# Whole kernel: two-order Chebyshev graph layer with residual and layer norm, software-pipelined by batch pair with a masked graph-attention layer, residual and layer norm, in raw Bass with hand-written semaphores

A Trainium2 kernel in raw Bass, reviewed for correctness before it was run.

## The reference

~~~python
import numpy as np
import jax
import jax.numpy as jnp
def _softmax(x, axis=-1):
    return jax.nn.softmax(x, axis=axis)
def _gelu(x):
    return jax.nn.gelu(x, approximate=True)
def _silu(x):
    return jax.nn.silu(x)
def _sigmoid(x):
    return jax.nn.sigmoid(x)
def _layernorm(x, axis=-1, eps=1e-05):
    m = jnp.mean(x, axis=axis, keepdims=True)
    v = jnp.var(x, axis=axis, keepdims=True)
    return (x - m) / jnp.sqrt(v + eps)
def _scatter_add(tgt, idx, src, axis=0):
    return tgt.at[idx].add(src)
def _segment_sum(src, seg, n):
    return jax.ops.segment_sum(src, seg, n)
kernel_name = 'mk_adj_resnorm_d2_adj_r2_614c04'
def setup_inputs(seed: int=0):
    np.random.seed(seed)
    _w = jnp.asarray
    def _rec_inputs():
        import jax
        import jax.numpy as jnp
        _gk = jax.random.key(seed)
        x = 7.22e-05 + 1 * jax.random.normal(jax.random.fold_in(_gk, 1), (8, 1024, 128), jnp.float32)
        _a = jax.random.bernoulli(jax.random.fold_in(_gk, 2), 0.00195312, (1024, 1024))
        _a = jnp.logical_or(_a, jnp.swapaxes(_a, -1, -2))
        _a = jnp.logical_or(_a, jnp.eye(1024, dtype=bool))
        _af = _a.astype(jnp.float32)
        _af = _af * jax.random.uniform(jax.random.fold_in(_gk, 3), (1024, 1024), jnp.float32, 0.05, 0.000976562)
        adj = _af
        return (x, adj)
    x, adj = _rec_inputs()
    def _L0_gnn_setup():
        import jax, jax.numpy as jnp
        import numpy as np
        B, N, F_IN, F_OUT, ORDERS = (32, 1024, 128, 128, 2)
        NUM_MATRICES = 2 * ORDERS + 1
        def _cheb_hops(x0, A, orders):
            hops = []
            x1 = jnp.einsum('bnf,nw->bwf', x0, A)
            hops.append(x1)
            xk_1, xk_2 = (x1, x0)
            for _ in range(2, orders + 1):
                x2 = 2.0 * jnp.einsum('bnf,nw->bwf', xk_1, A) - xk_2
                hops.append(x2)
                xk_1, xk_2 = (x2, xk_1)
            return hops
        key = jax.random.key(seed)
        k1, k2, k3, k4, k5 = jax.random.split(key, 5)
        X = jax.random.normal(k1, (B, N, F_IN), dtype=jnp.float32)
        A1 = jax.random.uniform(k2, (N, N), dtype=jnp.float32) * (2.0 / N)
        A2 = jax.random.uniform(k3, (N, N), dtype=jnp.float32) * (2.0 / N)
        stdv = 1.0 / np.sqrt(F_OUT)
        Theta1 = jax.random.uniform(k4, (F_IN * NUM_MATRICES, F_OUT), dtype=jnp.float32, minval=-stdv, maxval=stdv)
        bias = jax.random.uniform(k5, (F_OUT,), dtype=jnp.float32, minval=-stdv, maxval=stdv)
        return {'X': X, 'A1': A1, 'A2': A2, 'Theta1': Theta1, 'bias': bias}
    _L0_gnn_all = _L0_gnn_setup()
    _L0_gnn_in = {k: v for k, v in _L0_gnn_all.items() if k in ('Theta1', 'bias')}
    del _L0_gnn_all
    def _L1_gnn_setup():
        import jax, jax.numpy as jnp
        import numpy as np
        _NEG_INF = -1000000000.0
        ALPHA = 0.2
        key = jax.random.key(seed)
        k0, k1, k2, k3, k4 = jax.random.split(key, 5)
        B, N, F_IN, F_OUT = (8, 1024, 128, 128)
        x = jax.random.normal(k0, (B, N, F_IN), dtype=jnp.float32)
        adj = (jax.random.uniform(k1, (N, N)) < 0.02).astype(jnp.float32)
        W = jax.random.normal(k2, (F_IN, F_OUT), dtype=jnp.float32) * (1.0 / np.sqrt(F_IN))
        bound = float(np.sqrt(6.0 / (F_OUT + 1)))
        a_src = jax.random.uniform(k3, (F_OUT, 1), minval=-bound, maxval=bound, dtype=jnp.float32)
        a_dst = jax.random.uniform(k4, (F_OUT, 1), minval=-bound, maxval=bound, dtype=jnp.float32)
        return {'x': x, 'adj': adj, 'W': W, 'a_src': a_src, 'a_dst': a_dst}
    _L1_gnn_all = _L1_gnn_setup()
    _L1_gnn_in = {k: v for k, v in _L1_gnn_all.items() if k in ('W', 'a_src', 'a_dst')}
    del _L1_gnn_all
    return {'x': x, 'adj': adj, 'L0_gnn_Theta1': _L0_gnn_in['Theta1'], 'L0_gnn_bias': _L0_gnn_in['bias'], 'L1_gnn_W': _L1_gnn_in['W'], 'L1_gnn_a_src': _L1_gnn_in['a_src'], 'L1_gnn_a_dst': _L1_gnn_in['a_dst']}
def reference(x, adj, L0_gnn_Theta1, L0_gnn_bias, L1_gnn_W, L1_gnn_a_src, L1_gnn_a_dst):
    import jax
    import jax.numpy as jnp
    def _L0_gnn_ref(X, A1, A2, Theta1, bias):
        import jax, jax.numpy as jnp
        import numpy as np
        B, N, F_IN, F_OUT, ORDERS = (32, 1024, 128, 128, 2)
        NUM_MATRICES = 2 * ORDERS + 1
        def _cheb_hops(x0, A, orders):
            hops = []
            x1 = jnp.einsum('bnf,nw->bwf', x0, A)
            hops.append(x1)
            xk_1, xk_2 = (x1, x0)
            for _ in range(2, orders + 1):
                x2 = 2.0 * jnp.einsum('bnf,nw->bwf', xk_1, A) - xk_2
                hops.append(x2)
                xk_1, xk_2 = (x2, xk_1)
            return hops
        xs = [X] + _cheb_hops(X, A1, ORDERS) + _cheb_hops(X, A2, ORDERS)
        x = jnp.stack(xs, axis=2)
        b, n = (X.shape[0], X.shape[1])
        x = x.reshape(b, n, -1)
        out = jax.nn.relu(x @ Theta1 + bias)
        return out
    def _L1_gnn_ref(x, adj, W, a_src, a_dst):
        import jax, jax.numpy as jnp
        import numpy as np
        _NEG_INF = -1000000000.0
        ALPHA = 0.2
        h = jnp.einsum('bnf,fo->bno', x, W)
        N = h.shape[1]
        e_src = (h @ a_src)[..., 0]
        e_dst = (h @ a_dst)[..., 0]
        e = jax.nn.leaky_relu(e_src[:, :, None] + e_dst[:, None, :], negative_slope=ALPHA)
        adj_loops = jnp.clip(adj + jnp.eye(N, dtype=adj.dtype), 0.0, None)
        e = jnp.where(adj_loops[None, :, :] == 0, _NEG_INF, e)
        attn = jax.nn.softmax(e, axis=-1)
        attn = jnp.nan_to_num(attn, nan=0.0, posinf=0.0, neginf=0.0)
        h_prime = jnp.einsum('bij,bjo->bio', attn, h)
        return jax.nn.elu(h_prime)
    x = _layernorm(x + _L0_gnn_ref(x, adj, adj, L0_gnn_Theta1, L0_gnn_bias), axis=-1)
    x = _layernorm(x + _L1_gnn_ref(x, adj, L1_gnn_W, L1_gnn_a_src, L1_gnn_a_dst), axis=-1)
    return x
_drawn_inputs = setup_inputs
def setup_inputs(seed=0):
    import zlib
    import numpy as np
    out = dict(_drawn_inputs(seed))
    spreads = {}
    factors = {}
    for name, (base, spread) in spreads.items():
        noise = np.random.default_rng([zlib.crc32(name.encode()), seed]).standard_normal(out[name].shape)
        drawn = base * np.exp(spread * noise) if base else spread * noise
        out[name] = jnp.asarray(drawn.astype(out[name].dtype))
    for name, factor in factors.items():
        out[name] = (out[name] * factor).astype(out[name].dtype)
    return out
~~~

## The kernel

A first version; none has passed the check yet.

The kernel runs the eight batches as four pairs. Layer 0 of pair t overlaps layer 1 of pair t-1 inside one Fori body, with a prologue pass and an epilogue pass. The Chebyshev sum is folded into two hops by adjᵀ with combined theta blocks, each hop done as three float32r products of high and low parts. Attention builds transposed probabilities from row vectors A and B, takes the row maximum through a masked max of e_dst, and gets the softmax denominator from a ones column next to h.

~~~python
from contextlib import ExitStack
import concourse.bass as bass
from concourse import mybir
F32, F32R, BF16, U8 = mybir.dt.float32, mybir.dt.float32r, mybir.dt.bfloat16, mybir.dt.uint8
ALU = mybir.AluOpType
ACT = mybir.ActivationFunctionType
P = 128
B, N, F = 8, 1024, 128
K = N // P
PAIR = 2
GROUPS = B // PAIR
SLOTS = 2 * K
STEPS = PAIR * K
RING = 8
HB, MB = 2, 3
BANK = 512
HW = F + 3
PVW = F + 1
PV_PER_BANK = BANK // PVW
PV_BANKS = -(-K // PV_PER_BANK)
ALPHA, EPS, MASKED = 0.2, 1e-5, -1e30
XT_TILE, D_TILE, JUNK_TILE = 3, 5, 7
MAXES = {0: (0, range(0, 2)), 1: (0, range(2, 4)), 2: (0, range(4, 6)), 3: (0, range(6, 8)),
         4: (1, range(0, 4)), 5: (1, range(4, 8))}
STEPS_IN = {5: [0], 6: [1, 2], 7: [3, 4], 8: [5, 6], 9: [7], 10: [8], 11: [9, 10],
            12: [11, 12], 13: [13], 14: [14], 15: [15]}
EPI_SLOT = 10
class Signal:
    def __init__(self, sem, per, first, unit=1):
        self.sem, self.per, self.first, self.unit = sem, per, first, unit
    def level(self, t, i):
        return (t - self.first) * (self.per * self.unit) + (i + 1) * self.unit
def wait(eng, signal, t, i, up=None):
    level = signal.level(t, i)
    if up is not None:
        if not isinstance(level, int):
            register = eng.alloc_register()
            eng.reg_mov(register, level)
            level = register
        eng.wait_ge(up, 1)
    eng.wait_ge(signal.sem, level)
    if up is not None and not isinstance(level, int):
        eng.free_register(level)
def chebyshev_then_attention(nc, x, xt, adj, adjt, theta, bias, w, wt, a_src, a_dst, ident_in, out):
    with ExitStack() as ctx:
        def sb(name, shape, dt=F32):
            return ctx.enter_context(nc.sbuf_tensor(name, shape, dt))
        def sem(name):
            return ctx.enter_context(nc.semaphore(name))
        a_hi = sb("a_hi", [P, K, N], F32R)
        a_lo = sb("a_lo", [P, K, N], F32R)
        neg = sb("neg", [P, K, N], BF16)
        mask_t = sb("mask_t", [P, K, N], U8)
        y_hi = sb("y_hi", [P, K, PAIR * F], F32R)
        y_lo = sb("y_lo", [P, K, PAIR * F], F32R)
        z_hi = sb("z_hi", [P, K, PAIR * F], F32R)
        z_lo = sb("z_lo", [P, K, PAIR * F], F32R)
        xt_sb = sb("xt_sb", [P, K, PAIR, P])
        xn = sb("xn", [P, PAIR, K, F])
        xres = sb("xres", [P, PAIR, K, F])
        haug = sb("haug", [P, PAIR, K, HW])
        rows_ab = sb("rows_ab", [P, PAIR, 2, N])
        ring = sb("ring", [P, RING, N])
        ident = sb("ident", [P, P])
        t24 = sb("t24", [P, F])
        t13 = sb("t13", [P, F])
        t0 = sb("t0", [P, F])
        w_aug = sb("w_aug", [P, F + 2])
        ones = sb("ones", [P, P], F32R)
        bias_r = sb("bias_r", [P, PAIR * F], F32R)
        minus_half = sb("minus_half", [P, 2 * K])
        stats1 = sb("stats1", [P, PAIR, 6])
        mv1 = sb("mv1", [P, K, PAIR, 2])
        rstd1 = sb("rstd1", [P, K, PAIR])
        stats2 = sb("stats2", [P, K, 6])
        mv2 = sb("mv2", [P, K, 2])
        rstd2 = sb("rstd2", [P, K])
        d_col = sb("d_col", [P, PAIR, K])
        d02 = sb("d02", [P, PAIR, K])
        dmax = sb("dmax", [P, K])
        logit = sb("logit", [P, K])
        m_col = sb("m_col", [P, K])
        ab_col = sb("ab_col", [P, PAIR, 2, K])
        rsum = sb("rsum", [P, PAIR, K])
        hop_ps = ctx.enter_context(nc.psum_tensor("hop_ps", [P, HB, BANK], F32))
        misc_ps = ctx.enter_context(nc.psum_tensor("misc_ps", [P, MB, BANK], F32))
        pv_ps = ctx.enter_context(nc.psum_tensor("pv_ps", [P, PV_BANKS, BANK], F32))
        d_row = nc.dram_tensor("d_row", [PAIR, P, K], F32, kind="Internal").ap()
        ab_row = nc.dram_tensor("ab_row", [PAIR, P, 2, K], F32, kind="Internal").ap()
        consts_in, theta_in = sem("consts_in"), sem("theta_in")
        a_in = [sem(f"a_in{k}") for k in range(K)]
        at_in = [sem(f"at_in{k}") for k in range(K)]
        a_hi_done, a_lo_done, neg_done, mask_done = sem("a_hi_done"), sem("a_lo_done"), sem("neg_done"), sem("mask_done")
        theta_done, wa_mm, w_done, half_done, bias_done, dve_setup = (
            sem("theta_done"), sem("wa_mm"), sem("w_done"), sem("half_done"), sem("bias_done"), sem("dve_setup"))
        xt_in = [Signal(sem(f"xt_in{c}"), 1, 0, 16) for c in range(K)]
        x_in = Signal(sem("x_in"), 1, 0, 16)
        y_mm, y_hi_done, y_lo_done = (Signal(sem(s), K, 0) for s in ("y_mm", "y_hi_done", "y_lo_done"))
        hop_mm = Signal(sem("hop_mm"), SLOTS, 0)
        z_hi_done, z_lo_done = (Signal(sem(s), K, 0) for s in ("z_hi_done", "z_lo_done"))
        x1_done, bn1_done, mv1_done, eps1_done, rstd1_done, xn_done = (
            Signal(sem(s), K, 0) for s in ("x1_done", "bn1_done", "mv1_done", "eps1_done", "rstd1_done", "xn_done"))
        tr_mm, xt_ev, h_mm, h_ev = (Signal(sem(s), K, 1) for s in ("tr_mm", "xt_ev", "h_mm", "h_ev"))
        xres_in = Signal(sem("xres_in"), PAIR, 1, 16)
        d_ready, ab_ready = (Signal(sem(s), PAIR, 1) for s in ("d_ready", "ab_ready"))
        d_out, ab_out = (Signal(sem(s), PAIR, 1, 16) for s in ("d_out", "ab_out"))
        d_in = [Signal(sem(f"d_in{b}"), 1, 1, 16) for b in range(PAIR)]
        ab_in = [Signal(sem(f"ab_in{b}"), 1, 1, 16) for b in range(PAIR)]
        max_done, logit_done, m_done = Signal(sem("max_done"), STEPS, 1), Signal(sem("logit_done"), PAIR, 1), Signal(sem("m_done"), PAIR, 1)
        t2_done, z_done, exp_done, p_done, pv_mm = (
            Signal(sem(s), STEPS, 1) for s in ("t2_done", "z_done", "exp_done", "p_done", "pv_mm"))
        rsum_done, elu_done, w_sum, y_done, bn2_done, mv2_done, eps2_done, rstd2_done, out_done = (
            Signal(sem(s), PAIR, 1) for s in
            ("rsum_done", "elu_done", "w_sum", "y_done", "bn2_done", "mv2_done", "eps2_done", "rstd2_done", "out_done"))
        out_stored = Signal(sem("out_stored"), PAIR, 1, 16)
        def passes(eng, one_pass):
            one_pass(0, True, False)
            with eng.Fori(1, GROUPS) as t:
                one_pass(t, True, True)
            one_pass(GROUPS, False, True)
        def misc_free(eng, t, pos, layer0_only):
            prev = pos - MB
            if prev < 0:
                wait(eng, y_lo_done, t - 1, prev + K)
            elif prev < K:
                wait(eng, xt_ev, t, prev)
            elif prev < 2 * K:
                if not layer0_only:
                    wait(eng, h_ev, t, prev - K)
            else:
                wait(eng, y_lo_done, t, prev - 2 * K)
        block = ctx.enter_context(nc.Block())
        @block.sync
        def _(sp):
            for dst, src in ((ident[:], ident_in), (w_aug[:, 0:F], w)):
                sp.dma_start(dst, src).then_inc(consts_in, 16)
            sp.dma_start(xres[:, 1, 0, :], wt).then_inc(consts_in, 16)
            sp.dma_start(xres[:, 1, 1, 0:1], a_src).then_inc(consts_in, 16)
            sp.dma_start(xres[:, 1, 1, 1:2], a_dst).then_inc(consts_in, 16)
            sp.dma_start(xres[0:1, 1, 2, :], bias).then_inc(consts_in, 16)
            sp.dma_start(xres[1:2, 1, 2, :], bias).then_inc(consts_in, 16)
            for k in range(1, K, 2):
                sp.dma_start(ring[:, k, :], adj[:, k, :]).then_inc(a_in[k], 16)
            sp.dma_start(xn[:], x[0]).then_inc(x_in.sem, 16)
            for k in range(K):
                sp.wait_ge(a_hi_done, k + 1)
                sp.wait_ge(a_lo_done, k + 1)
                sp.wait_ge(neg_done, k + 1)
                sp.dma_start(ring[:, k, :], adjt[:, k, :]).then_inc(at_in[k], 16)
            def one_pass(t, layer0, layer1):
                if not layer1:
                    return
                wait(sp, xn_done, t - 1, K - 1)
                for b in range(PAIR):
                    sp.dma_start(xres[:, b], xn[:, b]).then_inc(xres_in.sem, 16)
                if layer0:
                    wait(sp, xres_in, t, PAIR - 1, theta_done)
                    wait(sp, tr_mm, t, K - 1)
                    sp.dma_start(xn[:], x[t]).then_inc(x_in.sem, 16)
                for b in range(PAIR):
                    wait(sp, d_ready, t, b)
                    sp.dma_start(d_row[b], d_col[:, b, :]).then_inc(d_out.sem, 16)
                    wait(sp, d_out, t, b)
                    sp.dma_start(ring[:, D_TILE + b, :],
                                 d_row[b].rearrange("(o p) k -> o (p k)", o=1).broadcast_to([P, N])).then_inc(d_in[b].sem, 16)
                for b in range(PAIR):
                    wait(sp, ab_ready, t, b)
                    sp.dma_start(ab_row[b], ab_col[:, b]).then_inc(ab_out.sem, 16)
                    wait(sp, ab_out, t, b)
                    sp.dma_start(rows_ab[:, b].rearrange("p a n -> p (a n)"),
                                 ab_row[b].rearrange("(o p) a k -> o (p a k)", o=1).broadcast_to([P, 2 * N])
                                 ).then_inc(ab_in[b].sem, 16)
                wait(sp, out_stored, t, PAIR - 1, theta_done)
            passes(sp, one_pass)
        @block.gpsimd
        def _(pool):
            nc.gpsimd.memset(minus_half[:], -0.5).then_inc(half_done, 1)
            pool.wait_ge(half_done, 1)
            def rstd1_of(t, c):
                wait(pool, mv1_done, t, c, half_done)
                nc.gpsimd.tensor_scalar(rstd1[:, c, :], mv1[:, c, :, 1], EPS, 1.0, ALU.add, ALU.mult).then_inc(eps1_done.sem, 1)
                wait(pool, eps1_done, t, c)
                nc.gpsimd.tensor_tensor(rstd1[:, c, :], rstd1[:, c, :], minus_half[:, 0:PAIR], ALU.pow).then_inc(rstd1_done.sem, 1)
            def rstd2_of(t, b):
                wait(pool, mv2_done, t, b, half_done)
                nc.gpsimd.tensor_scalar(rstd2[:], mv2[:, :, 1], EPS, 1.0, ALU.add, ALU.mult).then_inc(eps2_done.sem, 1)
                wait(pool, eps2_done, t, b)
                nc.gpsimd.tensor_tensor(rstd2[:], rstd2[:], minus_half[:, 0:K], ALU.pow).then_inc(rstd2_done.sem, 1)
            def store(t, b):
                wait(pool, out_done, t, b, half_done)
                pool.dma_start(out[t - 1][:, b], xres[:, b]).then_inc(out_stored.sem, 16)
            def one_pass(t, layer0, layer1):
                for slot in range(SLOTS):
                    if layer0 and slot >= K:
                        rstd1_of(t, slot - K)
                    if layer1 and slot == EPI_SLOT:
                        rstd2_of(t, 0)
                    if layer1 and slot == EPI_SLOT + 1:
                        store(t, 0)
                if layer1:
                    rstd2_of(t, 1)
                    store(t, 1)
            passes(pool, one_pass)
        @block.scalar
        def _(act):
            act.dma_start(xres[:, 0, 0:5, :], theta).then_inc(theta_in, 16)
            for c in range(K):
                act.dma_start(xt_sb[:, c], xt[0][:, c]).then_inc(xt_in[c].sem, 16)
            for k in range(0, K, 2):
                act.dma_start(ring[:, k, :], adj[:, k, :]).then_inc(a_in[k], 16)
            act.wait_ge(wa_mm, 1)
            nc.scalar.copy(w_aug[:, F:F + 2], misc_ps[:, 0, 0:2]).then_inc(w_done, 1)
            for k in range(K):
                act.wait_ge(a_in[k], 16)
                nc.scalar.copy(a_hi[:, k, :], ring[:, k, :]).then_inc(a_hi_done, 1)
            def copy_y_hi(t, c):
                wait(act, y_mm, t, c)
                if not (isinstance(t, int) and t == 0):
                    wait(act, hop_mm, t - 1, K - 1)
                nc.scalar.copy(y_hi[:, c, :], misc_ps[:, (2 * K + c) % MB, 0:PAIR * F]).then_inc(y_hi_done.sem, 1)
            def copy_z_hi(t, c):
                wait(act, hop_mm, t, c)
                if not (isinstance(t, int) and t == 0):
                    wait(act, hop_mm, t - 1, SLOTS - 1)
                nc.scalar.copy(z_hi[:, c, :], hop_ps[:, c % HB, 0:PAIR * F]).then_inc(z_hi_done.sem, 1)
            def second_branch(t, s):
                b, k = divmod(s, K)
                if k == 0:
                    wait(act, ab_in[b], t, 0)
                if s == 0:
                    wait(act, max_done, t, STEPS - 1)
                if s >= RING:
                    wait(act, pv_mm, t, s - RING)
                nc.scalar.activation(ring[:, s % RING, :].rearrange("p (k q) -> p k q", k=K),
                                     rows_ab[:, b].rearrange("p a n -> p (a n)").rearrange("p (q a k) -> p a k q", a=2, k=K)[:, 1],
                                     ACT.Identity, bias=d02[:, b, k:k + 1], scale=1.0).then_inc(t2_done.sem, 1)
            def exp(t, s):
                wait(act, z_done, t, s)
                nc.scalar.activation(ring[:, s % RING, :], ring[:, s % RING, :], ACT.Exp).then_inc(exp_done.sem, 1)
            def elu_parts(t, b):
                wait(act, rsum_done, t, b)
                flat = rows_ab[:, b]
                for i in range(K):
                    src = pv_ps[:, i // PV_PER_BANK, (i % PV_PER_BANK) * PVW + 1:(i % PV_PER_BANK + 1) * PVW]
                    nc.scalar.activation(flat[:, 0, i * F:(i + 1) * F], src, ACT.Relu, scale=rsum[:, b, i:i + 1])
                    last = nc.scalar.activation(flat[:, 1, i * F:(i + 1) * F], src, ACT.Exp, scale=rsum[:, b, i:i + 1])
                last.then_inc(elu_done.sem, 1)
            def one_pass(t, layer0, layer1):
                if layer0 and layer1:
                    for c in range(K):
                        wait(act, hop_mm, t - 1, K + c)
                        act.dma_start(xt_sb[:, c], xt[t][:, c]).then_inc(xt_in[c].sem, 16)
                if layer1:
                    for c in range(K):
                        wait(act, tr_mm, t, c)
                        nc.scalar.copy(ring[:, XT_TILE:XT_TILE + PAIR, c * P:(c + 1) * P],
                                       misc_ps[:, c % MB, 0:PAIR * P].rearrange("p (b q) -> p b q", b=PAIR)
                                       ).then_inc(xt_ev.sem, 1)
                    for i in range(K):
                        b, half = divmod(i, K // 2)
                        wait(act, h_mm, t, i)
                        nc.scalar.copy(haug[:, b, 2 * half:2 * half + 2, 1:HW],
                                       misc_ps[:, (K + i) % MB, :].rearrange("p (e n) -> p e n", e=2)[:, :, 0:F + 2]
                                       ).then_inc(h_ev.sem, 1)
                if layer0:
                    for c in range(K):
                        copy_y_hi(t, c)
                for slot in range(SLOTS):
                    if layer1:
                        for s in STEPS_IN.get(slot, []):
                            if s == 0:
                                second_branch(t, 0)
                            if s + 1 < STEPS and s != K - 1:
                                second_branch(t, s + 1)
                            if s == K:
                                pass
                            exp(t, s)
                            if s == K - 1:
                                second_branch(t, K)
                        if slot == EPI_SLOT:
                            elu_parts(t, 0)
                    if layer0 and slot < K:
                        copy_z_hi(t, slot)
                if layer1:
                    elu_parts(t, 1)
            passes(act, one_pass)
        @block.tensor
        def _(pe):
            pe.wait_ge(consts_in, 16 * 7)
            nc.tensor.matmul(misc_ps[:, 0, 0:2], xres[:, 1, 0, :], xres[:, 1, 1, 0:2], start=True, stop=True).then_inc(wa_mm, 1)
            pe.wait_ge(theta_done, 3)
            pe.wait_ge(w_done, 1)
            def transpose_x(t, c):
                wait(pe, xn_done, t - 1, c)
                misc_free(pe, t, c, False)
                for b in range(PAIR):
                    mm = nc.tensor.transpose(misc_ps[:, c % MB, b * P:(b + 1) * P], xn[:, b, c, :], ident[:])
                mm.then_inc(tr_mm.sem, 1)
            def project_h(t, i):
                b, half = divmod(i, K // 2)
                wait(pe, xt_ev, t, 2 * half + 1)
                misc_free(pe, t, K + i, False)
                for e in range(2):
                    k = 2 * half + e
                    mm = nc.tensor.matmul(misc_ps[:, (K + i) % MB, e * 256:e * 256 + F + 2],
                                          ring[:, XT_TILE + b, k * P:(k + 1) * P], w_aug[:], start=True, stop=True)
                mm.then_inc(h_mm.sem, 1)
            def project_y(t, c, layer1):
                pos = 2 * K + c
                wait(pe, xt_in[c], t, 0)
                if layer1 or c >= MB:
                    misc_free(pe, t, pos, not layer1)
                for b in range(PAIR):
                    mm = nc.tensor.matmul(misc_ps[:, pos % MB, b * F:(b + 1) * F], xt_sb[:, c, b, :], t24[:],
                                          start=True, stop=True)
                mm.then_inc(y_mm.sem, 1)
            def hop(t, slot):
                second, c = divmod(slot, K)
                hi, lo = (z_hi, z_lo) if second else (y_hi, y_lo)
                th = t0 if second else t13
                if c == 0:
                    wait(pe, z_lo_done if second else y_lo_done, t, K - 1)
                prev = slot - HB
                if prev >= K:
                    wait(pe, x1_done, t, prev - K)
                elif prev >= 0:
                    wait(pe, z_lo_done, t, prev)
                elif not (isinstance(t, int) and t == 0):
                    wait(pe, x1_done, t - 1, prev + K)
                dst = hop_ps[:, slot % HB, 0:PAIR * F]
                for k in range(K):
                    if isinstance(t, int) and slot == 0:
                        pe.wait_ge(a_lo_done, k + 1)
                        pe.wait_ge(a_hi_done, k + 1)
                    for n, (sta, mov) in enumerate(((a_hi, hi), (a_hi, lo), (a_lo, hi))):
                        last = k == K - 1 and n == 2
                        if last:
                            for b in range(PAIR):
                                nc.tensor.matmul(dst[:, b * F:(b + 1) * F], xt_sb[:, c, b, :], th[:],
                                                 start=False, stop=False)
                            if second:
                                nc.tensor.matmul(dst, ones[:], bias_r[:], start=False, stop=False)
                        mm = nc.tensor.matmul(dst, sta[:, k, c * P:(c + 1) * P], mov[:, k, :],
                                              start=(k == 0 and n == 0), stop=last)
                mm.then_inc(hop_mm.sem, 1)
            def pv(t, s):
                b, k = divmod(s, K)
                wait(pe, p_done, t, s)
                if s == K:
                    wait(pe, elu_done, t, 0)
                for i in range(K):
                    bank, at = divmod(i, PV_PER_BANK)
                    mm = nc.tensor.matmul(pv_ps[:, bank, at * PVW:(at + 1) * PVW],
                                          ring[:, s % RING, i * P:(i + 1) * P], haug[:, b, k, 0:PVW],
                                          start=(k == 0 and at == 0), stop=(k == K - 1), skip_group_check=True)
                mm.then_inc(pv_mm.sem, 1)
            def one_pass(t, layer0, layer1):
                if layer1:
                    for c in range(K):
                        transpose_x(t, c)
                    for i in range(K):
                        project_h(t, i)
                if layer0:
                    for c in range(K):
                        project_y(t, c, layer1)
                for slot in range(SLOTS):
                    if layer0:
                        hop(t, slot)
                    if layer1:
                        for s in STEPS_IN.get(slot - 1, []):
                            pv(t, s)
                if layer1:
                    for s in STEPS_IN[SLOTS - 1]:
                        pv(t, s)
            passes(pe, one_pass)
        @block.vector
        def _(dve):
            v = nc.vector
            chain = [0]
            def link(ins):
                chain[0] += 1
                ins.then_inc(dve_setup, 1)
                dve.wait_ge(dve_setup, chain[0])
            dve.wait_ge(theta_in, 16)
            th = xres[:, 0]
            link(v.tensor_tensor(t24[:], th[:, 2, :], th[:, 4, :], ALU.add))
            v.tensor_tensor(t0[:], th[:, 0, :], t24[:], ALU.subtract).then_inc(theta_done, 1)
            v.tensor_tensor(t13[:], th[:, 1, :], th[:, 3, :], ALU.add).then_inc(theta_done, 1)
            dve.wait_ge(theta_done, 2)
            v.tensor_scalar(t24[:], t24[:], 2.0, None, ALU.mult).then_inc(theta_done, 1)
            dve.wait_ge(consts_in, 16 * 7)
            link(v.memset(haug[:, :, :, 0:1], 1.0))
            link(v.memset(xres[:, 1, 3, :], 1.0))
            link(v.tensor_copy(ones[:], xres[:, 1, 3, :]))
            link(v.memset(xres[:, 1, 4, :], 0.0))
            link(v.tensor_copy(bias_r[:, 0:F], xres[:, 1, 4, :]))
            link(v.tensor_copy(bias_r[:, F:2 * F], xres[:, 1, 4, :]))
            two = slice(0, 2)
            link(v.tensor_copy(bias_r[two, 0:F], xres[two, 1, 2, :]))
            link(v.tensor_tensor(xres[two, 1, 3, :], xres[two, 1, 2, :], bias_r[two, 0:F].bitcast(F32), ALU.subtract))
            link(v.tensor_scalar(xres[two, 1, 4, :], bias_r[two, 0:F].bitcast(F32), ident[two, 0:1], None, ALU.mult))
            for b in range(PAIR):
                link(v.scalar_tensor_tensor(bias_r[two, b * F:(b + 1) * F], xres[two, 1, 3, :], ident[two, 1:2],
                                            xres[two, 1, 4, :], ALU.mult, ALU.add))
            def split_a(k):
                dve.wait_ge(a_in[k], 16)
                v.tensor_scalar(neg[:, k, :], ring[:, k, :], 0.0, MASKED, ALU.is_le, ALU.mult).then_inc(dve_setup, 1)
                chain[0] += 1
                dve.wait_ge(a_hi_done, k + 1)
                v.tensor_tensor(a_lo[:, k, :], ring[:, k, :], a_hi[:, k, :].bitcast(F32), ALU.subtract).then_inc(a_lo_done, 1)
                diag = ring[:, k, k * P:(k + 1) * P]
                dve.wait_ge(a_lo_done, k + 1)
                link(v.tensor_tensor(diag, diag, ident[:], ALU.add))
                v.tensor_scalar(neg[:, k, k * P:(k + 1) * P], diag, 0.0, MASKED, ALU.is_le, ALU.mult).then_inc(neg_done, 1)
            def mask_of(k):
                dve.wait_ge(at_in[k], 16)
                link(v.tensor_scalar(mask_t[:, k, :], ring[:, k, :], 0.0, None, ALU.is_gt))
                diag = ring[:, k, k * P:(k + 1) * P]
                link(v.tensor_tensor(diag, diag, ident[:], ALU.add))
                v.tensor_scalar(mask_t[:, k, k * P:(k + 1) * P], diag, 0.0, None, ALU.is_gt).then_inc(mask_done, 1)
            def sub_y_lo(t, c):
                wait(dve, y_hi_done, t, c)
                v.tensor_tensor(y_lo[:, c, :], misc_ps[:, (2 * K + c) % MB, 0:PAIR * F], y_hi[:, c, :].bitcast(F32),
                                ALU.subtract).then_inc(y_lo_done.sem, 1)
            def sub_z_lo(t, c):
                wait(dve, z_hi_done, t, c)
                v.tensor_tensor(z_lo[:, c, :], hop_ps[:, c % HB, 0:PAIR * F], z_hi[:, c, :].bitcast(F32),
                                ALU.subtract).then_inc(z_lo_done.sem, 1)
            def residual0(t, c):
                if c == 0:
                    wait(dve, x_in, t, 0)
                wait(dve, hop_mm, t, K + c)
                v.scalar_tensor_tensor(xn[:, :, c, :], hop_ps[:, c % HB, 0:PAIR * F].rearrange("p (b f) -> p b f", b=PAIR),
                                       0.0, xn[:, :, c, :], ALU.max, ALU.add).then_inc(x1_done.sem, 1)
                wait(dve, x1_done, t, c)
                for b in range(PAIR):
                    last = v.bn_stats(stats1[:, b, :], xn[:, b, c, :])
                last.then_inc(bn1_done.sem, 1)
                wait(dve, bn1_done, t, c, theta_done)
                for b in range(PAIR):
                    last = v.bn_aggr(mv1[:, c, b, :], stats1[:, b, :])
                last.then_inc(mv1_done.sem, 1)
            def normalise0(t, c):
                wait(dve, rstd1_done, t, c)
                for b in range(PAIR):
                    last = v.tensor_scalar(xn[:, b, c, :], xn[:, b, c, :], mv1[:, c, b, 0:1], rstd1[:, c, b:b + 1],
                                           ALU.subtract, ALU.mult)
                last.then_inc(xn_done.sem, 1)
            def d_columns(t, b):
                wait(dve, h_ev, t, (b + 1) * K // 2 - 1)
                v.tensor_copy(d_col[:, b, :], haug[:, b, :, F + 2])
                v.tensor_scalar(d02[:, b, :], haug[:, b, :, F + 2], ALPHA, None, ALU.mult).then_inc(d_ready.sem, 1)
            def masked_max(t, b, k):
                if k == 0:
                    wait(dve, d_in[b], t, 0, theta_done)
                v.tensor_tensor_reduce(ring[:, JUNK_TILE, :].rearrange("p (k q) -> p k q", k=K),
                                       neg[:, k, :].rearrange("p (k q) -> p k q", k=K),
                                       ring[:, D_TILE + b, :].rearrange("p (q k) -> p k q", k=K),
                                       1.0, 4 * MASKED, ALU.add, ALU.max, dmax[:, k:k + 1]).then_inc(max_done.sem, 1)
                wait(dve, max_done, t, b * K + k, theta_done)
            def ab_columns(t, b):
                s = haug[:, b, :, F + 1]
                v.tensor_tensor(logit[:], s, dmax[:], ALU.add).then_inc(logit_done.sem, 1)
                wait(dve, logit_done, t, b)
                v.scalar_tensor_tensor(m_col[:], logit[:], ALPHA, logit[:], ALU.mult, ALU.max).then_inc(m_done.sem, 1)
                wait(dve, m_done, t, b)
                v.tensor_tensor(ab_col[:, b, 0, :], s, m_col[:], ALU.subtract)
                v.scalar_tensor_tensor(ab_col[:, b, 1, :], s, ALPHA, m_col[:], ALU.mult, ALU.subtract).then_inc(ab_ready.sem, 1)
            def exponent(t, s):
                b, k = divmod(s, K)
                if k == 0:
                    wait(dve, ab_in[b], t, 0)
                wait(dve, t2_done, t, s)
                tile = ring[:, s % RING, :].rearrange("p (k q) -> p k q", k=K)
                v.scalar_tensor_tensor(tile, rows_ab[:, b].rearrange("p a n -> p (a n)").rearrange("p (q a k) -> p a k q", a=2, k=K)[:, 0],
                                       haug[:, b, k, F + 2:F + 3], tile, ALU.add, ALU.max).then_inc(z_done.sem, 1)
            def mask_p(t, s):
                wait(dve, exp_done, t, s)
                v.scalar_tensor_tensor(ring[:, s % RING, :], ring[:, s % RING, :], 1.0, mask_t[:, s % K, :],
                                       ALU.min, ALU.mult).then_inc(p_done.sem, 1)
            def row_sums(t, b):
                wait(dve, pv_mm, t, (b + 1) * K - 1)
                for bank in range(PV_BANKS):
                    lo, hi = bank * PV_PER_BANK, min(K, (bank + 1) * PV_PER_BANK)
                    last = v.reciprocal(rsum[:, b, lo:hi], pv_ps[:, bank, 0:(hi - lo - 1) * PVW + 1:PVW])
                last.then_inc(rsum_done.sem, 1)
            def residual1(t, b):
                wait(dve, elu_done, t, b)
                wait(dve, xres_in, t, PAIR - 1)
                y = xres[:, b].rearrange("p k f -> p (k f)")
                v.scalar_tensor_tensor(y, rows_ab[:, b, 1, :], 1.0, y, ALU.min, ALU.add).then_inc(w_sum.sem, 1)
                wait(dve, w_sum, t, b)
                v.scalar_tensor_tensor(y, rows_ab[:, b, 0, :], -1.0, y, ALU.add, ALU.add).then_inc(y_done.sem, 1)
                wait(dve, y_done, t, b)
                for k in range(K):
                    last = v.bn_stats(stats2[:, k, :], xres[:, b, k, :])
                last.then_inc(bn2_done.sem, 1)
                wait(dve, bn2_done, t, b, theta_done)
                for k in range(K):
                    last = v.bn_aggr(mv2[:, k, :], stats2[:, k, :])
                last.then_inc(mv2_done.sem, 1)
            def normalise1(t, b):
                wait(dve, rstd2_done, t, b)
                for k in range(K):
                    last = v.tensor_scalar(xres[:, b, k, :], xres[:, b, k, :], mv2[:, k, 0:1], rstd2[:, k:k + 1],
                                           ALU.subtract, ALU.mult)
                last.then_inc(out_done.sem, 1)
            for k in range(K):
                split_a(k)
            def one_pass(t, layer0, layer1):
                if layer1:
                    for b in range(PAIR):
                        d_columns(t, b)
                if layer0:
                    for c in range(K):
                        sub_y_lo(t, c)
                if layer0 and not layer1:
                    for k in range(K):
                        mask_of(k)
                for slot in range(SLOTS):
                    if layer1:
                        if slot in MAXES:
                            b, blocks = MAXES[slot]
                            for k in blocks:
                                masked_max(t, b, k)
                            if blocks[-1] == K - 1:
                                ab_columns(t, b)
                        for s in STEPS_IN.get(slot, []):
                            exponent(t, s)
                            if s % K:
                                mask_p(t, s - 1)
                            if s % K == K - 1:
                                mask_p(t, s)
                        if slot == EPI_SLOT:
                            row_sums(t, 0)
                            residual1(t, 0)
                        if slot == EPI_SLOT + 1:
                            normalise1(t, 0)
                    if layer0:
                        if slot < K:
                            sub_z_lo(t, slot)
                        else:
                            residual0(t, slot - K)
                            if slot > K:
                                normalise0(t, slot - K - 1)
                if layer0:
                    normalise0(t, K - 1)
                if layer1:
                    row_sums(t, 1)
                    residual1(t, 1)
                    normalise1(t, 1)
            passes(dve, one_pass)
def kernel(**inputs):
    import numpy as np
    import concourse.bacc as bacc
    from concourse.bass_utils import run_bass_kernel_spmd
    x, adj = np.asarray(inputs["x"]), np.asarray(inputs["adj"])
    theta, w = np.asarray(inputs["L0_gnn_Theta1"]), np.asarray(inputs["L1_gnn_W"])
    blocks = theta.shape[0] // F
    by_block = lambda a: a.reshape(P, K, P, K).transpose(0, 1, 3, 2).reshape(P, K, N)
    laid = {
        "x": x.reshape(GROUPS, PAIR, P, K, F).transpose(0, 2, 1, 3, 4),
        "xt": x.reshape(GROUPS, PAIR, P, K, F).transpose(0, 4, 3, 1, 2),
        "adj": by_block(adj),
        "adjt": by_block(adj.T),
        "theta": theta.reshape(blocks, F, F).transpose(1, 0, 2),
        "bias": np.asarray(inputs["L0_gnn_bias"]).reshape(1, F),
        "w": w,
        "wt": w.T,
        "a_src": np.asarray(inputs["L1_gnn_a_src"]),
        "a_dst": np.asarray(inputs["L1_gnn_a_dst"]),
        "ident_in": np.eye(P, dtype=np.float32),
    }
    laid = {name: np.ascontiguousarray(a) for name, a in laid.items()}
    nc = bacc.Bacc("TRN2", target_bir_lowering=False, num_devices=1)
    aps = {name: nc.dram_tensor(f"in_{name}", a.shape, mybir.dt.from_np(a.dtype), kind="ExternalInput").ap()
           for name, a in laid.items()}
    out = nc.dram_tensor("out_0", [GROUPS, P, PAIR, K, F], F32, kind="ExternalOutput").ap()
    chebyshev_then_attention(nc, out=out, **aps)
    r = run_bass_kernel_spmd(nc, [{f"in_{name}": a for name, a in laid.items()}], core_ids=[0])
    got = np.asarray(r.results[0]["out_0"])
    return got.reshape(GROUPS, P, PAIR, K, F).transpose(0, 2, 1, 3, 4).reshape(B, N, F)
~~~

## The check

The check is the build for the chip, then a run in the instruction-level simulator with its race detector on. The run must end, and the outputs must be finite and agree with the reference within bounds. The ways it can end:

A. it passes
B. a data race: two accesses to the same memory (SBUF, PSUM or DRAM) that nothing orders, a PSUM bank conflict among them
C. a semaphore race: a wait that different increments can meet, or an increment or clear that is not ordered with a wait and can change what the wait sees
D. deadlock or hang: instructions wait on each other for ever, whether the build finds the cycle, the simulator stops, or the run times out
E. NaN or inf turns up in an output or on the way
F. wrong values: finite, but they differ from the reference by more than the check allows
G. a read of memory that was never written or still holds another tile's data, or an access out of bounds
H. the build refuses the kernel: no space, an operand or instruction that the hardware rules do not allow, or a check of the builder such as low-precision accumulation
I. the chip stops the program with an error

## The review, before the run

**Algebra and layout.** Node n is p*K+k everywhere. `y = x·2(T2+T4)`, `z = Aᵀy + x(T1+T3)` and `Aᵀz + x(T0-T2-T4) + bias` equal the reference because both supports are `adj`. `t0` reads `t24` before it is doubled, held by `dve.wait_ge(theta_done, 2)`. The diagonal is added to `ring` only after `a_lo` is taken. `max(A_i+d_j, B_i+0.2d_j)` is the leaky ReLU minus its row maximum. `(q a k)` and `(k q)` address the same nodes. Bias reaches PSUM as row 0 high plus row 1 low.

**Space.** SBUF comes to about 210,100 bytes per partition, against about 212,992 usable according to the Trainium skill's "SBUF — State Buffer" page. PSUM is 2+3+3 = 8 banks. About 80 semaphores are used.

**misc_ps.** There are 24 positions per pass and 24 % 3 = 0, so banks line up across passes. `misc_free` waits on the reader three positions back: positions 0..2 on `y_lo_done(t-1, 5..7)`, 16..18 on `h_ev(t, 5..7)`. ACT reads y before DVE does, through `y_hi_done`.

**hop_ps.** Slot s waits on `z_lo_done(s-2)` or `x1_done(s-2-K)`. Slots 0 and 1 wait on `x1_done(t-1, 6..7)`. No bank has two engines in it.

**pv_ps.** `start=(k == 0 and at == 0)` clears a bank's written-bits once, so the other column groups overwrite and then accumulate, as the skill's "PSUM — Partial Sum Buffer" page allows. b=1 waits on `elu_done(t, 0)`. The next pass is held through `residual1`, then `p_done`.

**ring.**
- Tiles 3,4 hold xᵀ. They are rewritten after `tr_mm(t)`, which follows `pv(t-1,15)` in PE order. Softmax steps reuse them after every `h_mm`.
- Tiles 5,6 are loaded after `out_stored(t-1)`. They and junk tile 7 are released by `max_done(t, 15)`.
- Steps s≥8 wait on `pv_mm(s-8)`.
- The adjᵀ reload waits on `a_hi_done`, `a_lo_done` and `neg_done`.

**xn, xres, xt_sb, rows_ab.** `xn` is reloaded after `xres_in` and `tr_mm(t,7)`. `xres` is rewritten after both stores. `xt_sb[c]` is reloaded after `hop_mm(t-1,K+c)`. `rows_ab[b]` becomes ELU scratch after `rsum_done`, and its next DMA follows `out_stored`.

**DVE self-dependences.** Short chains carry waits (`x1_done`, `bn1_done`, `max_done`, `logit_done`, `w_sum`, `y_done`). Nobody waits on `mask_done`, but DVE waits on later increments of its own before it first reads `mask_t`.

**Counts.** The levels match: 16 per pass for `hop_mm`, `max_done` and `pv_mm`, 8 for the chunk signals, 2 for the pair signals. `xres_in` and `out_stored` have two DMAs in flight, but only the full 32 is awaited. `d_in`, `ab_in` and `xt_in` each have at most one DMA in flight.

**Deadlock.** The slots were traced across engines.
- Slot 5: `second_branch(0)` needs all 16 maxima, which DVE issues before `exponent(0)`.
- Slot 10: PE `pv(7)`, DVE `row_sums(0)`, ACT `elu_parts(0)`, DVE `residual1(0)` form a chain. `exp(8)` needs only `exponent(8)`, which DVE issues earlier.
- Slots 10 and 11 on Pool: `rstd2_of(0)` precedes `rstd1_of(3)`, and DVE's `normalise1(0)` precedes `residual0(3)`.

No cycle was found, and passes 0 and 4 close as well.

**Numerics and uninitialised reads.** e_dst is of order one, so exp stays small, and `min 1` guards the masked entries. The self loop keeps denominators positive. Every column read from `misc_ps` has been written. The three-product split drops only low times low.

**Least trust.** The `wait` helper with `up` comes first: a hand-allocated register, `reg_mov` of a loop expression, an extra wait that is already met, then a free. Next are fp32 matmuls on half the columns inside an open float32r group in `hop`, without `skip_group_check`. The Pool `ALU.pow` and the `tensor_tensor_reduce` operand rules also depend on the builder. None of these shows an actual violation in the code.

Chances: A 0.60, B 0.10, C 0.03, D 0.05, E 0.02, F 0.06, G 0.03, H 0.10, I 0.01.
Forecast: A.

## The result

The version passed the check.

## Why

The one run shown passed. No variant with a part removed is shown, so every slip below is not run.

**hop_ps, two banks for 16 slots.** The banks are handed on by `wait(pe, z_lo_done, t, prev)` and `wait(pe, x1_done, t, prev - K)`, with `prev = slot - HB`. Slot 2 writes bank 0 only after ACT has made `z_hi` and DVE has subtracted it for chunk 0, because `sub_z_lo` waits on `z_hi_done`. Slot 10 waits for `x1_done` of chunk 0, which slot 8 filled. Waiting one chunk too early would let PE write a bank that DVE still reads. At the pass boundary the order holds twice: hop slot 0 also waits for `y_lo_done(t, 7)`, which DVE issues after `residual0` of the previous pass.

**misc_ps, three banks for 24 positions.** `misc_free` waits for the reader of `pos - MB`. Bank numbers restart each pass, and 24 is a multiple of 3. So position 0 finds position 21 of the previous pass in its bank, which `y_lo_done(t - 1, 5)` releases. A bank count that does not divide 24 would release the wrong bank.

**pv_ps.** `start=(k == 0 and at == 0)` clears a bank's written-bits once per batch, on that batch's first matmul issued there. The other column groups find clear bits and overwrite. With `start` on every group at k = 0, the clear for `at` = 1 would make group 0's k = 1 product overwrite its k = 0 product. The sums would then be wrong, and a row whose unmasked entries all lie in chunk 0 would get a denominator of 0.

**ring.** `if s >= RING: wait(act, pv_mm, t, s - RING)` keeps step 8 from writing tile 0 before pv step 0 has read it. In the epilogue pass no other wait orders those two. In passes 1 to 3 ACT's wait on `hop_mm` of slot 7 in `copy_z_hi` orders them too, since pv step 0 stands before that hop in PE order.

**xn.** The reload `sp.dma_start(xn[:], x[t])` follows `wait(sp, xres_in, t, PAIR - 1, theta_done)` and `wait(sp, tr_mm, t, K - 1)`. The first waits for the copies to `xres`, which read `xn`.

**Progress at slot 10.** In DVE order `exponent` and `mask_p` for step 7 stand in slot 9, and `row_sums(t, 0)` stands in slot 10. PE issues pv step 7 in its slot 10, after a hop that needs only `x1_done` of chunk 0, from DVE slot 8. So DVE waits for PE, and everything PE needs stands earlier in DVE's code. With `EPI_SLOT` at 8, `row_sums` would stand before the `mask_p(t, 7)` that its own wait depends on, and the kernel would hang.

**Numbers.** Three products (`a_hi`·hi, `a_hi`·lo, `a_lo`·hi) drop only low times low. Unmasked exponents are at most about 0, since the row maximum is subtracted. Masked ones are capped by `ALU.min` with 1.0 before the zero mask. `neg` and `mask_t` test against 0 after the identity is added to the diagonal, which agrees with the reference's clip followed by `== 0`.

**Not settled.** The pass does not show how much error margin remains. It does not say which of the waits are needed; some are covered by another path, such as `elu_done` before pv step 8, which `p_done` already implies. It shows that the builder accepted the fp32 matmuls inside the float32r group, `ALU.pow` on Pool and the register-based `wait`, but not where the limits of those rules lie.

## On a chip

The simulator pass leaves open the accuracy of the chip's own tables: the Trainium skill's page "ScalarE: Activation LUTs" gives up to 165 ULP measured for exp, and nothing shown says how closely the simulator follows that or how much margin the check leaves. Speed and behaviour under real engine and DMA timing are also open; nothing shown measures them.

## The review in hindsight

The forecast was right. What decided it was naming the releasing signal for each reused buffer with its index, such as "positions 0..2 on `y_lo_done(t-1, 5..7)`" and "Steps s≥8 wait on `pv_mm(s-8)`", and then tracing slots 10 and 11 across PE, ACT, DVE and Pool in code order.

The places it trusted least were builder questions: the `wait` helper with `up`, fp32 matmuls in an open float32r group, `ALU.pow` on Pool and `tensor_tensor_reduce`. It kept 0.10 for a refusal and did not turn that doubt into a fault without a line to show it. The build accepted all of them.

A small gap is the mask. The review checked that the diagonal is added after `a_lo` is taken, but did not state that `is_le` and `is_gt` against 0 agree with the reference's clip and equality test. They do, whatever the sign of `adj`.

## What to carry to other kernels

In a software-pipelined kernel with hand-written semaphores, name for each reused slot the exact earlier reader that releases it, and check the pass boundary separately: where bank numbers restart each pass and the wait goes back by the number of banks, the number of uses per pass must be a multiple of the number of banks, unless another wait orders the boundary. Where several accumulation groups are open at once in one PSUM bank and quadrant, only the first matmul issued there may clear the written-bits, and the groups must use disjoint columns. For deadlock, follow each engine's code order and confirm that what a wait needs does not stand behind that wait.
